# A change to a kernel

A Trainium2 kernel in Tile for eight cores. Each change is traced through the code before it is run; then its result is given, and at the end why.

## The inputs

From the reference program:

~~~python
kernel_name = 'mk_conv_preact_d1_conv_nhwc128_r4_3df941'
_drawn_inputs = setup_float32
def setup_float32(seed: int=0):
    np.random.seed(seed)
    _w = jnp.asarray
    def _rec_inputs():
        import jax
        import jax.numpy as jnp
        _gk = jax.random.key(0)
        x = -0.0003957 + 1 * jax.random.normal(jax.random.fold_in(_gk, 1), (32, 56, 56, 32), jnp.float32)
        return x
    x = _rec_inputs()
    def _L0_conv_setup():
        import jax, jax.numpy as jnp
        import numpy as np
        M_FILTERS = 5
        key = jax.random.key(0)
        ks = jax.random.split(key, 5)
        X = jax.random.normal(ks[0], (32, 56, 56, 32), dtype=jnp.float32)
        W = jax.random.normal(ks[1], (3, 3, 32, 32), dtype=jnp.float32) * 0.1
        beta = jax.random.normal(ks[2], (3,), dtype=jnp.float32)
        v = jax.random.normal(ks[3], (3,), dtype=jnp.float32) * 0.1
        bias = jax.random.normal(ks[4], (3,), dtype=jnp.float32) * 0.1
        return {'X': X, 'W': W, 'beta': beta, 'v': v, 'bias': bias, 'stride': 1}
    _L0_conv_all = _L0_conv_setup()
    _L0_conv_in = {k: v for k, v in _L0_conv_all.items() if k in ('W', 'beta', 'v', 'bias')}
    del _L0_conv_all
    return {'x': x, 'L0_conv_W': _L0_conv_in['W'], 'L0_conv_beta': _L0_conv_in['beta'], 'L0_conv_v': _L0_conv_in['v'], 'L0_conv_bias': _L0_conv_in['bias']}
def setup_float32(seed=0):
    import zlib
    import numpy as np
    out = dict(_drawn_inputs(seed))
    spreads = {}
    factors = {'L0_conv_bias': 34.0}
    for name, (base, spread) in spreads.items():
        noise = np.random.default_rng([zlib.crc32(name.encode()), seed]).standard_normal(out[name].shape)
        drawn = base * np.exp(spread * noise) if base else spread * noise
        out[name] = jnp.asarray(drawn.astype(out[name].dtype))
    for name, factor in factors.items():
        out[name] = (out[name] * factor).astype(out[name].dtype)
    return out
def setup_inputs():
    return {k: jnp.asarray(v).astype(jnp.bfloat16) for k, v in setup_float32(0).items()}
~~~

## The kernel

This version passes the check below.

~~~python
import ml_dtypes
import numpy as np
from concourse import mybir
from concourse.libnrt import PhysicalAddress, get_dma_mask_from_physical, logical_to_physical_core_id
H = 56
C = 32
HW = 28 * C
NB = 7
RP = 112
SLOT = {-1: 0, 6: 1, 7: 8, **{j: j + 2 for j in range(6)}}
ORDER = (6, 0, 1, 2, 3, 4, 5)
NW = 9216.0
NPIX = float(H * H)
EPS = 1e-5 * NPIX / 4
def input_shard_spec():
    return {"x": (("core_a", "core_b", "hbm"), None, None, None)}
def _const_table():
    p = np.arange(128)
    dl = (p[:, None] % 32 == p[None, :] % 32).astype(np.float32)
    g = p // 32
    ident = (p[:, None] == np.arange(128)[None, :]).astype(np.float32)
    smul = np.array([-1.0, -0.5, 0.5, 1.0])[g][:, None]
    coefn = np.array([[-1, 0, 0, 0, 1], [1, -1, 0, 0, 0], [0, 0, 1, -1, 0], [0, 0, 0, 1, -1]])[g]
    coefs = np.array([[2, 0, 0, 0, 2], [-2, 2, 0, 0, 0], [0, 0, -2, 2, 0], [0, 0, 0, -2, 2]])[g]
    sel = np.array([[-1, 0, 0, 0, -1], [1, -1, 0, 0, 0], [0, 0, 1, -1, 0], [0, 0, 0, 1, -1]])[g] * 0.5
    rows = np.array([[0, 0.5, -0.5, 0, 0], [0, 1, -1, 0, 0], [0, -2, 2, 0, 0], [0, 0, 0, 0, 144],
                     [0, 0, 0, 0, -2]])
    rows = np.tile(rows.reshape(1, -1), (128, 1))
    t = np.concatenate([smul, coefn, coefs, sel, rows, ident, dl], 1).astype(np.float32)
    return t.astype(ml_dtypes.bfloat16)
def kernel(tc, ins, outs):
    nc = tc.nc
    bf, f32 = mybir.dt.bfloat16, mybir.dt.float32
    OP, AF, ET = mybir.AluOpType, mybir.ActivationFunctionType, mybir.EngineType
    x, out = ins["x"], outs[0]
    w = ins["L0_conv_W"]
    xi = x.rearrange("i h (s w) c -> i (h s) (w c)", s=2)
    ov = out.rearrange("(r i) h (s w) c -> i (h s) r (w c)", r=8, s=2)
    V, A, T, P = nc.vector, nc.scalar, nc.tensor, nc.gpsimd
    tab = _const_table()
    chunks = (((0, 3), (3, 7), (7, 11), (11, 15), (15, 19), (19, 28)),
              ((0, 7), (7, 11), (11, 15), (15, 19), (19, 23), (23, 28)),
              ((0, 7), (7, 11), (11, 15), (15, 23), (23, 28)), ((0, 7), (7, 15), (15, 23), (23, 28)))
    stores = (((0, 11), (11, 19), (19, 28)),) * 2 + (((0, 15), (15, 28)),) * 2
    with tc.sbuf_pool(name="cst", bufs=1) as cst, tc.sbuf_pool(name="wrk", bufs=2) as wrk, \
            tc.psum_pool(name="pp", bufs=1) as pp:
        def bank(k, shape, dt=f32, name="ps"):
            return pp.tile(shape, dt, name=name, tag=f"b{k}")
        def ctile(shape, dt, name):
            return cst.tile(shape, dt, name=name)
        xs = [ctile([128 if i == 0 else RP, HW], bf, f"x{i}") for i in range(4)]
        wc = ctile([128, 72], bf, "wc")
        wq = ctile([128, 3, 3, C], bf, "wq")
        wi = ctile([128, 3, 3, C], bf, "wi")
        ct = ctile([128, tab.shape[1]], bf, "ct")
        par = ctile([128, 3, 3], bf, "par")
        St = [ctile([128, NB + 2, 116], bf, f"St{i}") for i in range(4)]
        land = [ctile([RP, 8, HW], bf, f"land{i}") for i in range(4)]
        one1 = ctile([128, 1], f32, "one1")
        oneb = ctile([128, 1], bf, "oneb")
        epst = ctile([128, 1], f32, "epst")
        onw = ctile([128, 128], f32, "onw")
        zb = ctile([128, 512], bf, "zb")
        Wt = ctile([128, 3, 6, C], bf, "Wt")
        G = ctile([128, 128], f32, "G")
        NI = ctile([128, 128], bf, "NI")
        BD = ctile([128, 3, 128], bf, "BD")
        SMUL = ct[:, 0:1]
        CN, CS, SEL, SELC, CCN, CCS, KN, KW = (ct[:, 1 + 5 * k:6 + 5 * k] for k in range(8))
        I128 = ct[:, 41:169]
        ident = ct[:RP, 41:41 + RP]
        DL = ct[:, 169:297]
        wqf = wq[:].rearrange("p a b o -> p (a b o)")
        def manual():
            return tc.manual_schedule(engines={ET.PE, ET.DVE, ET.Activation, ET.Pool, ET.SP})
        def kp(i):
            return 128 if i == 0 else RP
        with manual():
            def load(i):
                nc.sync.dma_start(out=xs[i][:RP], in_=xi[i])
            tabd = nc.inline_tensor(tab, name="ctab")
            wif = wi[:].rearrange("p a b o -> p (a b o)").bitcast(f32)
            P.memset(wif[32:64], 0.0)
            P.memset(wif[64:128], 0.0)
            V.memset(xs[0][:].bitcast(f32), 0.0)
            V.memset(zb[:].bitcast(f32), 0.0)
            V.memset(one1[:], 1.0)
            A.activation(out=one1[:], in_=one1[:], func=AF.Sqrt)
            nc.sync.dma_start(out=wc[:], in_=w.rearrange("a b i o -> (a b i o)").rearrange("(p f) -> p f", p=128))
            nc.sync.dma_start(out=ct[:], in_=tabd[:])
            nc.sync.dma_start(out=wi[:32].rearrange("i a b o -> i (a b) o"), in_=w.rearrange("a b i o -> i (a b) o"))
            load(0)
            for k, n in ((1, "L0_conv_v"), (0, "L0_conv_beta"), (2, "L0_conv_bias")):
                nc.sync.dma_start(out=par[:, k], in_=ins[n][:].partition_broadcast(128))
            for i in range(1, 4):
                load(i)
            V.memset(onw[:], 1.0 / NW)
            V.memset(oneb[:], 1.0)
            V.memset(epst[:], 1e-5)
            P.memset(Wt[:], 0.0)
            for i, t in enumerate(St):
                P.memset(t[:, :, 0:2], 0.0)
                P.memset(t[:, :, 114:116], 0.0)
                P.memset(t[:, 0], 0.0)
                P.memset(t[:, 8], 0.0)
                if i == 0:
                    P.tensor_scalar(out=G[:], in0=DL, scalar1=1.0 / NPIX, scalar2=None, op0=OP.mult)
            hv = ctile([128, 3], f32, "hv")
            nbs, bbs = ctile([128, 1], f32, "nbs"), ctile([128, 1], f32, "bbs")
            bb = ctile([128, 2, 3], f32, "bb")
            warm = bank(0, [128, 512], name="warm")
            def spin(n, cols):
                for _ in range(n):
                    T.matmul(warm[:, :cols], zb[:, :128], zb[:, :cols], start=True, stop=True)
            wacc = ctile([128, 2], f32, "wacc")
            wscr = ctile([128, 2, 72], f32, "wscr")
            spin(15, 128)
            V.tensor_scalar(out=wscr[:, 0], in0=wc[:], scalar1=1.0, scalar2=0.0, op0=OP.mult, op1=OP.add,
                            accum_out=wacc[:, 0:1])
            A.activation(out=wscr[:, 1], in_=wc[:], func=AF.Square, accum_out=wacc[:, 1:2])
            pw0 = bank(1, [128, 2], name="pw0")
            T.matmul(pw0[:], onw[:], wacc[:], start=True, stop=True)
            def gram(i, b):
                g = bank(b, [128, 128], name="g")
                for j in range(NB):
                    blk = xs[i][:, j * 128:(j + 1) * 128]
                    T.matmul(g[:, :128], blk, blk, start=j == 0, stop=j == NB - 1)
                return g
            def sums(i, b):
                g = bank(b, [128, 1], name="gs")
                for j in range(NB):
                    T.matmul(g[:], xs[i][:, j * 128:(j + 1) * 128], oneb[:kp(i)], start=j == 0, stop=j == NB - 1)
                return g
            xT = [ctile([128, NB, RP], bf, f"xT{i}") for i in range(4)]
            sx = [ctile([128, 3], f32, f"sx{i}") for i in range(4)]
            mm = [ctile([128, 3], f32, f"m{i}") for i in range(4)]
            tn = [ctile([128, 3], f32, f"tn{i}") for i in range(4)]
            def turn(i, b, k0=0, k1=NB):
                pt = bank(b, [128, k1 - k0, RP], bf, name="pt")
                for k in range(k0, k1):
                    j = ORDER[k]
                    T.transpose(pt[:, k - k0], xs[i][:, j * 128:(j + 1) * 128], ct[:kp(i), 41:41 + RP])
                return pt
            def keep(i, pt):
                A.activation(out=xT[i][:].rearrange("p k r -> p (k r)"), in_=pt[:].rearrange("p k r -> p (k r)"),
                             func=AF.Copy, accum_out=sx[i][:, 0:1])
                if i > 1:
                    A.mul(out=sx[i][:, 2:3], in_=sx[i][:, 0:1], mul=-1.0)
            def diag(i, g):
                scr = wrk.tile([128, 128], bf, name="scr", tag="scr")
                V.scalar_tensor_tensor(out=scr[:], in0=g[:], scalar=EPS, in1=NI[:], op0=OP.add, op1=OP.mult,
                                       accum_out=sx[i][:, 1:2])
            def group(i, b):
                if i == 1:
                    P.tensor_scalar(out=sx[i][:, 2:3], in0=sx[i][:, 0:1], scalar1=-1.0, scalar2=None, op0=OP.mult)
                pg = bank(b, [128, 3], name="pg")
                T.matmul(pg[:], G[:], sx[i][:], start=True, stop=True)
                return pg
            def thr_a(i, pg):
                V.tensor_scalar(out=mm[i][:, 0:1], in0=pg[:, 0:1], scalar1=pg[:, 2:3], scalar2=pg[:, 1:2],
                                op0=OP.mult, op1=OP.max)
            def thr_c(i, pg):
                A.activation(out=mm[i][:, 2:3], in_=pg[:, 1:2], func=AF.Sqrt, bias=mm[i][:, 0:1], scale=-1.0)
            def thr_d(i, pg):
                V.tensor_scalar(out=tn[i][:], in0=hv[:], scalar1=mm[i][:, 2:3], scalar2=pg[:, 0:1], op0=OP.mult,
                                op1=OP.add)
            def above(i, j0, j1, mid=None):
                u = [wrk.tile([128, j1 - j0, RP], bf, name=f"c{k}", tag=f"c{k}{j0}{j1}") for k in range(3)]
                for k in range(3):
                    if mid:
                        mid(k)
                    V.tensor_scalar(out=u[k][:], in0=xT[i][:, j0:j1], scalar1=tn[i][:, k:k + 1], scalar2=None,
                                    op0=OP.is_gt)
                return u
            def steps(i, j0, j1):
                u = [wrk.tile([128, j1 - j0, RP], bf, name=f"u{k}", tag=f"u{k}{j0}{j1}") for k in range(3)]
                for k in range(3):
                    V.tensor_scalar(out=u[k][:], in0=xT[i][:, j0:j1], scalar1=tn[i][:, k:k + 1],
                                    scalar2=b2[:, k:k + 1], op0=OP.is_gt, op1=OP.mult)
                return u
            def levels(i, j0, j1):
                Sd = St[i]
                u = steps(i, j0, j1)
                t = wrk.tile([128, j1 - j0, RP], bf, name="u3", tag=f"u3{j0}{j1}")
                V.scalar_tensor_tensor(out=t[:], in0=u[0][:], scalar=nbs[:], in1=u[1][:], op0=OP.add, op1=OP.add)
                V.tensor_tensor(out=Sd[:, j0 + 1:j1 + 1, 2:114], in0=t[:], in1=u[2][:], op=OP.add)
            def blend(u, j0, j1, b):
                ps = bank(b, [128, j1 - j0, RP], name="ps")
                for k in range(3):
                    T.matmul(ps[:], BD[:, k], u[k][:, j0:j1], start=k == 0, stop=k == 2)
                return ps
            def put(ps, Sd, j0, j1, eng=A):
                o = Sd[:, j0 + 1:j1 + 1, 2:114]
                if eng is A:
                    A.activation(out=o, in_=ps[:], func=AF.Identity, bias=nbs[:], scale=1.0)
                else:
                    V.tensor_scalar(out=o, in0=ps[:], scalar1=nbs[:], scalar2=None, op0=OP.add)
            def side(Sd, slot, h):
                return Sd[:, slot, 2:114].rearrange("p (r s) -> p r s", s=2)[:, :, h]
            def halo_a(Sd, copy=V.tensor_copy):
                copy(out=side(Sd, 0, 1), in_=side(Sd, SLOT[6], 0))
            def halo_b(Sd, copy=V.tensor_copy):
                copy(out=side(Sd, 8, 0), in_=side(Sd, SLOT[0], 1))
            def conv(i, a, b, bk):
                pc = bank(bk, [RP, 512], name="pc")
                n = (b - a) * C
                T.matmul(pc[:, :n], ident, xs[i][:RP, a * C:b * C], start=True, stop=False)
                todo = []
                for dy in range(3):
                    for j in range(-1, NB + 1):
                        lo, hi = max(a, 4 * j - 1), min(b, 4 * j + 5)
                        if lo < hi:
                            todo.append((dy, j, lo, hi))
                for k, (dy, j, lo, hi) in enumerate(todo):
                    p0 = lo - (4 * j - 1)
                    T.matmul(pc[:, (lo - a) * C:(hi - a) * C], St[i][:, SLOT[j], 2 * dy:2 * dy + RP],
                             Wt[:, dy, p0:p0 + hi - lo, :], start=False, stop=k == len(todo) - 1)
                return pc
            def evac(pc, i, a, b):
                A.activation(out=land[i][:, 0, a * C:b * C], in_=pc[:, :(b - a) * C], func=AF.Identity, bias=kc[:RP],
                             scale=1.0)
            pwq = bank(2, [128, 288], name="pwq")
            T.matmul(pwq[:], DL, wi[:].rearrange("p a b o -> p (a b o)"), start=True, stop=True)
            spin(3, 128)
            g0 = gram(0, 3)
            gs0 = sums(0, 4)
            pt0 = turn(0, 5, 0, 4)
            mean = ctile([128, 1], f32, "mean")
            nvar = ctile([128, 1], f32, "nvar")
            std = ctile([128, 1], f32, "std")
            tk = ctile([128, 1], f32, "tk")
            bins, cc_, nz = ctile([128, 2, 5], f32, "bins"), ctile([128, 2, 5], f32, "cc_"), ctile([128, 4], f32, "nz")
            sg, sgc = ctile([128, 3, 3, C], bf, "sg"), ctile([32, 3, 3, C], bf, "sgc")
            zscr = ctile([128, 360], bf, "zscr")
            V.tensor_scalar(out=NI[:], in0=I128, scalar1=-1.0, scalar2=None, op0=OP.mult)
            V.tensor_scalar(out=cc_[:, 1], in0=KW, scalar1=wacc[:, 0:1], scalar2=None, op0=OP.mult)
            V.tensor_scalar(out=nvar[:], in0=pw0[:, 0:1], scalar1=pw0[:, 0:1], scalar2=pw0[:, 1:2],
                            op0=OP.mult, op1=OP.subtract)
            V.tensor_copy(out=mean[:], in_=pw0[:, 0:1])
            A.activation(out=std[:], in_=nvar[:], func=AF.Sqrt, scale=-1.0)
            A.copy(out=wqf, in_=pwq[:])
            V.scalar_tensor_tensor(out=zscr[:, 288:], in0=wc[:], scalar=mean[:], in1=wc[:], op0=OP.is_gt, op1=OP.mult,
                                   accum_out=nz[:, 3:4])
            V.tensor_scalar(out=tk[:], in0=SMUL, scalar1=std[:], scalar2=mean[:], op0=OP.mult, op1=OP.add)
            A.activation(out=wscr[:, 0], in_=wc[:], func=AF.Sign, scale=-1.0, bias=mean[:], accum_out=nz[:, 2:3])
            V.scalar_tensor_tensor(out=cc_[:, 1], in0=CCS, scalar=nz[:, 3:4], in1=cc_[:, 1], op0=OP.mult, op1=OP.add)
            A.activation(out=sg[:].rearrange("p a b o -> p (a b o)"), in_=wqf, func=AF.Sign, scale=-1.0, bias=tk[:],
                         accum_out=nz[:, 0:1])
            V.scalar_tensor_tensor(out=zscr[:, :288], in0=wqf, scalar=tk[:], in1=wqf, op0=OP.is_gt, op1=OP.mult,
                                   accum_out=nz[:, 1:2])
            P.tensor_copy(out=cc_[:, 0], in_=KN)
            P.tensor_scalar(out=cc_[:, 0, 1:3], in0=CCN[:, 1:3], scalar1=nz[:, 2:3], scalar2=None, op0=OP.mult)
            for k in range(3):
                P.tensor_scalar(out=BD[:, k], in0=I128, scalar1=par[:, 0, k:k + 1], scalar2=2.0, op0=OP.mult,
                                op1=OP.mult)
            V.scalar_tensor_tensor(out=bins[:, 1], in0=CS, scalar=nz[:, 1:2], in1=cc_[:, 1], op0=OP.mult, op1=OP.add)
            diag(0, g0)
            A.copy(out=sx[0][:, 0:1], in_=gs0[:])
            A.mul(out=sx[0][:, 2:3], in_=gs0[:], mul=-1.0)
            V.scalar_tensor_tensor(out=bins[:, 0], in0=CN, scalar=nz[:, 0:1], in1=cc_[:, 0], op0=OP.mult, op1=OP.add)
            A.activation(out=sgc[:].rearrange("p a b o -> p (a b o)"), in_=wqf[:32], func=AF.Sign, scale=-1.0,
                         bias=mean[:32])
            b2 = ctile([128, 3], f32, "b2")
            V.tensor_scalar(out=hv[:], in0=par[:, 1], scalar1=-1.0, scalar2=0.5, op0=OP.mult, op1=OP.add)
            V.tensor_scalar(out=bb[:, 1], in0=par[:, 0], scalar1=-1.0, scalar2=0.0, op0=OP.mult, op1=OP.add,
                            accum_out=nbs[:])
            V.scalar_tensor_tensor(out=bb[:, 0], in0=par[:, 0], scalar=1.0, in1=par[:, 2], op0=OP.mult, op1=OP.mult,
                                   accum_out=bbs[:])
            pg0 = group(0, 2)
            pn = bank(1, [128, 2, 5], name="pn")
            T.matmul(pn[:], onw[:], bins[:], start=True, stop=True)
            A.copy(out=xT[0][:, 0:4], in_=pt0[:])
            ptb = turn(0, 0, 4, 7)
            pt1 = turn(1, 6)
            g1 = gram(1, 3)
            g2 = gram(2, 4)
            rr, ff, al = ctile([128, 5], f32, "rr"), ctile([128, 5], f32, "ff"), ctile([128, 2], f32, "al")
            fs = ctile([128, 2, 5], f32, "fs")
            Dm, Dc = ctile([128, 128], bf, "Dm"), ctile([32, 128], bf, "Dc")
            kc = ctile([128, 1], f32, "kc")
            thr_a(0, pg0)
            V.reciprocal(rr[:], pn[:, 0])
            V.tensor_tensor(out=ff[:], in0=pn[:, 1], in1=rr[:], op=OP.mult)
            P.tensor_tensor(out=kc[:], in0=ff[:, 4:5], in1=bbs[:], op=OP.mult)
            V.tensor_scalar(out=b2[:], in0=par[:, 0], scalar1=2.0, scalar2=None, op0=OP.mult)
            V.scalar_tensor_tensor(out=fs[:, 0], in0=ff[:], scalar=1.0, in1=SEL, op0=OP.mult, op1=OP.mult,
                                   accum_out=al[:, 0:1])
            V.scalar_tensor_tensor(out=fs[:, 1], in0=ff[:], scalar=1.0, in1=SELC, op0=OP.mult, op1=OP.mult,
                                   accum_out=al[:, 1:2])
            thr_c(0, pg0)
            A.copy(out=xT[0][:, 4:], in_=ptb[:])
            V.tensor_scalar(out=Dm[:], in0=DL, scalar1=al[:, 0:1], scalar2=None, op0=OP.mult)
            thr_d(0, pg0)
            V.tensor_scalar(out=Dc[:], in0=DL[:32], scalar1=al[:32, 1:2], scalar2=None, op0=OP.mult)
            keep(1, pt1)
            pw = bank(1, [128, 3, 3, C], name="pw")
            T.matmul(pw[:], Dm[:], sg[:, :, ::-1], start=True, stop=False)
            T.matmul(pw[:], Dc[:], sgc[:, :, ::-1], start=False, stop=True)
            u = above(0, 0, 4)
            for q in range(4):
                r = slice(32 * q, 32 * q + 32)
                A.copy(out=Wt[r, :, q:q + 3], in_=pw[r])
            ps0 = bank(7, [128, 2, RP], name="ps0")
            ps1 = bank(2, [128, 2, RP], name="ps1")
            for k in range(3):
                T.matmul(ps0[:], BD[:, k], u[k][:, 0:2], start=k == 0, stop=k == 2)
                T.matmul(ps1[:], BD[:, k], u[k][:, 2:4], start=k == 0, stop=k == 2)
            pt2 = turn(2, 5)
            ub = []
            def mid(k):
                if k == 1:
                    diag(1, g1)
                    put(ps0, St[0], 0, 2, V)
                elif k == 2:
                    halo_a(St[0])
            u = above(0, 4, 7, mid)
            pg = group(1, 3)
            put(ps1, St[0], 2, 4)
            keep(2, pt2)
            thr_a(1, pg)
            thr_c(1, pg)
            def out(i, k, b, mid=None):
                c = chunks[i][k]
                pc = conv(i, *c, b)
                if mid:
                    mid()
                evac(pc, i, *c)
            ps = bank(6, [128, 3, RP], name="ps")
            for k in range(3):
                if k == 2:
                    out(0, 0, 0)
                T.matmul(ps[:], BD[:, k], u[k][:], start=k == 0, stop=k == 2)
            put(ps, St[0], 4, 7, V)
            out(0, 1, 1)
            out(0, 2, 7)
            thr_d(1, pg)
            halo_b(St[0])
            ua = above(1, 0, 4)
            out(0, 3, 2)
            out(0, 4, 0)
            diag(2, g2)
            pg = group(2, 3)
            psa = blend(ua, 0, 4, 5)
            ub = above(1, 4, 7)
            thr_a(2, pg)
            thr_c(2, pg)
            thr_d(2, pg)
            put(psa, St[1], 0, 4)
            halo_a(St[1], A.copy)
            out(0, 5, 1)
            levels(2, 0, 7)
            halo_a(St[2])
            halo_b(St[2])
            out(1, 0, 2)
            out(1, 1, 0)
            psb = blend(ub, 0, 3, 6)
            put(psb, St[1], 4, 7)
            halo_b(St[1], A.copy)
            g3 = gram(3, 4)
            pt3 = turn(3, 5)
            diag(3, g3)
            out(1, 2, 7, lambda: keep(3, pt3))
            out(1, 3, 2)
            out(1, 4, 0)
            pg = group(3, 3)
            out(1, 5, 1)
            thr_a(3, pg)
            thr_c(3, pg)
            thr_d(3, pg)
            levels(3, 0, 7)
            halo_a(St[3])
            halo_b(St[3])
            n = 0
            for i in range(2, 4):
                for k in range(len(chunks[i])):
                    out(i, k, (7, 2, 0, 1)[n % 4])
                    n += 1
        sends = [[[(c[0] * C, c[1] * C) for c in chunks[i] if a <= c[0] < b] for a, b in stores[i]] for i in range(4)]
        pieces = [(i, st[0][0], st[-1][1], st) for i in range(4) for st in sends[i]]
        with tc.collective(replica_groups=[list(range(8))], shared_outs=[t[:, 1:] for t in land], sems=len(pieces)) as cc:
            for arm in tc.SwitchCoreId([ET.Pool, ET.SP], n=512):
                r = arm.logical % 8
                me = arm.pa.phys
                if r == 0:
                    cc.wait_entry_barrier(synchronizes=[t[:, 1:] for t in land])
                    srcs = [logical_to_physical_core_id(arm.logical + s, arm.node_id_4, trn_type="TRN2")
                            for s in range(1, 8)]
                    inc = sum(bin(get_dma_mask_from_physical(s, me)).count("1") for s in srcs)
                    for k, (i, f0, f1, st) in enumerate(pieces):
                        cc.wait_inc(cc.sems[k], inc * len(st), acquire=[land[i][:, 1:, f0:f1]])
                        nc.sync.dma_start(out=ov[i, :, :, f0:f1], in_=land[i][:, :, f0:f1])
                else:
                    dst = logical_to_physical_core_id(arm.logical - r, arm.node_id_4, trn_type="TRN2")
                    pa = PhysicalAddress.from_phys(dst, node_id=arm.node_id_4)
                    m = get_dma_mask_from_physical(me, dst)
                    for k, (i, _, _, st) in enumerate(pieces):
                        for f0, f1 in st:
                            cc.remote_dma(land[i][:, r, f0:f1], land[i][:, 0, f0:f1], remote_sem=cc.sems[k],
                                          pid=pa.pnc, routing_id=pa.rid, dma_engine_mask=m)
~~~

## The check

Each version is built for the chip and then run in the instruction-level simulator with its race detector on. The run must end, and the outputs must be finite and agree with the reference within bounds. A version can fail by a data race, a semaphore race, a deadlock, NaN or inf, wrong values, a read of memory that it has not written, or a refusal by the build. The simulator fills memory that was never written with NaN and refuses most reads of bytes that still belong to an earlier tile. Tile gives a tile its slot at its first write; tiles of one tag take their slots in the order in which the code first writes them, while other ready work may be reordered; a deadlock over slots is found when the kernel is built.

## Change 1, to the kernel above

~~~diff
--- before.py
+++ after.py
@@ -38,7 +38,7 @@
     ov = out.rearrange("(r i) h (s w) c -> i (h s) r (w c)", r=8, s=2)
     V, A, T, P = nc.vector, nc.scalar, nc.tensor, nc.gpsimd
     tab = _const_table()
-    chunks = (((0, 3), (3, 7), (7, 11), (11, 15), (15, 19), (19, 28)),
+    chunks = (((0, 3), (3, 7), (7, 11), (11, 15), (15, 19), (19, 23), (23, 28)),
               ((0, 7), (7, 11), (11, 15), (15, 19), (19, 23), (23, 28)),
               ((0, 7), (7, 11), (11, 15), (15, 23), (23, 28)), ((0, 7), (7, 15), (15, 23), (23, 28)))
     stores = (((0, 11), (11, 19), (19, 28)),) * 2 + (((0, 15), (15, 28)),) * 2
@@ -216,9 +216,12 @@
                     T.matmul(pc[:, (lo - a) * C:(hi - a) * C], St[i][:, SLOT[j], 2 * dy:2 * dy + RP],
                              Wt[:, dy, p0:p0 + hi - lo, :], start=False, stop=k == len(todo) - 1)
                 return pc
-            def evac(pc, i, a, b):
-                A.activation(out=land[i][:, 0, a * C:b * C], in_=pc[:, :(b - a) * C], func=AF.Identity, bias=kc[:RP],
-                             scale=1.0)
+            def evac(pc, i, a, b, eng=A):
+                o, p = land[i][:, 0, a * C:b * C], pc[:, :(b - a) * C]
+                if eng is A:
+                    A.activation(out=o, in_=p, func=AF.Identity, bias=kc[:RP], scale=1.0)
+                else:
+                    V.tensor_scalar(out=o, in0=p, scalar1=kc[:RP], scalar2=None, op0=OP.add)
             pwq = bank(2, [128, 288], name="pwq")
             T.matmul(pwq[:], DL, wi[:].rearrange("p a b o -> p (a b o)"), start=True, stop=True)
             spin(3, 128)
@@ -306,64 +309,66 @@
                 T.matmul(ps0[:], BD[:, k], u[k][:, 0:2], start=k == 0, stop=k == 2)
                 T.matmul(ps1[:], BD[:, k], u[k][:, 2:4], start=k == 0, stop=k == 2)
             pt2 = turn(2, 5)
-            ub = []
+            pg = group(1, 3)
             def mid(k):
                 if k == 1:
                     diag(1, g1)
                     put(ps0, St[0], 0, 2, V)
                 elif k == 2:
                     halo_a(St[0])
+                    thr_a(1, pg)
             u = above(0, 4, 7, mid)
-            pg = group(1, 3)
             put(ps1, St[0], 2, 4)
+            thr_c(1, pg)
             keep(2, pt2)
-            thr_a(1, pg)
-            thr_c(1, pg)
-            def out(i, k, b, mid=None):
+            diag(2, g2)
+            thr_d(1, pg)
+            def out(i, k, b, mid=None, eng=A):
                 c = chunks[i][k]
                 pc = conv(i, *c, b)
                 if mid:
                     mid()
-                evac(pc, i, *c)
+                evac(pc, i, *c, eng)
             ps = bank(6, [128, 3, RP], name="ps")
             for k in range(3):
                 if k == 2:
-                    out(0, 0, 0)
+                    out(0, 0, 0, eng=V)
                 T.matmul(ps[:], BD[:, k], u[k][:], start=k == 0, stop=k == 2)
             put(ps, St[0], 4, 7, V)
             out(0, 1, 1)
             out(0, 2, 7)
-            thr_d(1, pg)
+            ua = above(1, 0, 4)
             halo_b(St[0])
-            ua = above(1, 0, 4)
             out(0, 3, 2)
             out(0, 4, 0)
-            diag(2, g2)
-            pg = group(2, 3)
             psa = blend(ua, 0, 4, 5)
             ub = above(1, 4, 7)
+            put(psa, St[1], 0, 4)
+            halo_a(St[1], A.copy)
+            out(0, 5, 1)
+            out(0, 6, 7)
+            psb = blend(ub, 0, 3, 6)
+            put(psb, St[1], 4, 7)
+            halo_b(St[1], A.copy)
+            out(1, 0, 2)
+            out(1, 1, 0)
+            pg = group(2, 3)
             thr_a(2, pg)
             thr_c(2, pg)
             thr_d(2, pg)
-            put(psa, St[1], 0, 4)
-            halo_a(St[1], A.copy)
-            out(0, 5, 1)
-            levels(2, 0, 7)
+            levels(2, 0, 4)
             halo_a(St[2])
+            levels(2, 4, 7)
             halo_b(St[2])
-            out(1, 0, 2)
-            out(1, 1, 0)
-            psb = blend(ub, 0, 3, 6)
-            put(psb, St[1], 4, 7)
-            halo_b(St[1], A.copy)
+            out(1, 2, 1)
+            out(1, 3, 7)
             g3 = gram(3, 4)
             pt3 = turn(3, 5)
             diag(3, g3)
-            out(1, 2, 7, lambda: keep(3, pt3))
-            out(1, 3, 2)
-            out(1, 4, 0)
+            keep(3, pt3)
+            out(1, 4, 2)
+            out(1, 5, 0)
             pg = group(3, 3)
-            out(1, 5, 1)
             thr_a(3, pg)
             thr_c(3, pg)
             thr_d(3, pg)
@@ -373,7 +378,7 @@
             n = 0
             for i in range(2, 4):
                 for k in range(len(chunks[i])):
-                    out(i, k, (7, 2, 0, 1)[n % 4])
+                    out(i, k, (1, 7, 2, 0)[n % 4])
                     n += 1
         sends = [[[(c[0] * C, c[1] * C) for c in chunks[i] if a <= c[0] < b] for a, b in stores[i]] for i in range(4)]
         pieces = [(i, st[0][0], st[-1][1], st) for i in range(4) for st in sends[i]]
@@ -382,13 +387,17 @@
                 r = arm.logical % 8
                 me = arm.pa.phys
                 if r == 0:
+                    for i, _, f1, _ in pieces[:2]:
+                        f0 = 0 if f1 == pieces[0][2] else pieces[0][2]
+                        nc.sync.dma_start(out=ov[i, :, 0, f0:f1], in_=land[i][:, 0, f0:f1])
                     cc.wait_entry_barrier(synchronizes=[t[:, 1:] for t in land])
                     srcs = [logical_to_physical_core_id(arm.logical + s, arm.node_id_4, trn_type="TRN2")
                             for s in range(1, 8)]
                     inc = sum(bin(get_dma_mask_from_physical(s, me)).count("1") for s in srcs)
                     for k, (i, f0, f1, st) in enumerate(pieces):
                         cc.wait_inc(cc.sems[k], inc * len(st), acquire=[land[i][:, 1:, f0:f1]])
-                        nc.sync.dma_start(out=ov[i, :, :, f0:f1], in_=land[i][:, :, f0:f1])
+                        r0 = 1 if k < 2 else 0
+                        nc.sync.dma_start(out=ov[i, :, r0:, f0:f1], in_=land[i][:, r0:, f0:f1])
                 else:
                     dst = logical_to_physical_core_id(arm.logical - r, arm.node_id_4, trn_type="TRN2")
                     pa = PhysicalAddress.from_phys(dst, node_id=arm.node_id_4)
~~~

### Trace

1. The diff in its own order.
- `chunks[0]`: (19, 28) becomes (19, 23), (23, 28), so image 0 has seven chunks. This touches `sends` and `pieces`.
- `evac` gains `eng`; the V branch reads `pc` and `kc` and writes `land`.
- `pg = group(1, 3)` (bank tag b3) moves above `def mid`, and `thr_a(1, pg)` moves into `mid(2)`.
- `thr_c(1, pg)`, `diag(2, g2)` (bank b4) and `thr_d(1, pg)` move earlier; `out` gains `eng`, and `out(0, 0, 0, eng=V)` uses it.
- `above(1, 0, 4)` now precedes `halo_b(St[0])`. The outs of image 1, `psb`, `group(2, 3)` and `keep(3, pt3)` are reordered, and `levels(2, ...)` is split into 0..4 and 4..7 (new tags `u*04`, `u*47`).
- The last loop's banks become (1, 7, 2, 0).
- Core 0 stores its own row of two pieces early; the later stores start at `r0`.

2. Chunks and semaphores. With `stores[0]` = (0,11), (11,19), (19,28), the groups for image 0 hold 3, 2 and 2 chunks. Sender and receiver both use the same `pieces`: the sender loops over `st`, and the receiver waits `inc * len(st)`. The third piece has two sends and waits `2 * inc`. The counts agree.

3. Early stores. `pieces[0]` is (0, 0, 352, ...) and `pieces[1]` is (0, 352, 608, ...). In the new loop f1 = 352 gives f0 = 0, and f1 = 608 gives f0 = 352. They store row 0, and with `r0 = 1` for k < 2 the later stores take rows 1..7. For k = 2 onward `r0 = 0`. No output row is left out or written twice. Row 0 lies outside `t[:, 1:]`, so no peer writes it.

4. `evac` on V: input is fp32 PSUM `[112, n]`, output is bf16 SBUF, and the scalar is `kc[:RP]`, an fp32 `[112, 1]`. There is one PSUM tensor input, which the Trainium skill allows for VectorE. `kc` is written by `P.tensor_tensor` earlier. This is legal.

5. The moved `group(1, 3)`. What must exist when it is traced? Its lines are:
`P.tensor_scalar(out=sx[i][:, 2:3], in0=sx[i][:, 0:1], ...)`
`pg = bank(b, [128, 3], name="pg")`
`T.matmul(pg[:], G[:], sx[i][:], start=True, stop=True)`
The matmul reads all three columns of `sx[1]`. Column 0 is written by `keep(1, pt1)`, which comes earlier. Column 2 is written by the Pool line. Column 1 has one writer, `accum_out=sx[i][:, 1:2]` in `diag(1, g1)`.

6. Where does `diag(1, g1)` stand now? It is called inside `mid` at `k == 1`, and `mid` runs only through `u = above(0, 4, 7, mid)`. In the new order `pg = group(1, 3)` comes first, then `def mid`, then `above`. At k = 0 nothing of `diag` runs; at k = 1 `diag(1, g1)` runs, after the matmul has been recorded. In the old text `group(1, 3)` stood after `above`, so column 1 was written by then. Now the matmul reads a column of `sx[1]` that no earlier line writes: `sx` comes from `ctile`, with no memset of it anywhere.

7. The bank under the same call. `g1 = gram(1, 3)` holds tag b3, and pool `pp` has `bufs=1`. `pg` also takes tag b3. A slot passes on only once all accessors of the earlier tile are done, and the last accessor of `g1` is `diag(1, g1)`, which reads `in0=g[:]`. Can `diag` run before the `pg` matmul and free the slot? `diag` writes `sx[1][:, 1:2]`, which the matmul reads earlier in code order, so `diag` is ordered behind the matmul as a write after a read. The matmul in turn waits for b3, held by `g1` until `diag` has read it.
The chain is: `pg` matmul → release of `g1` → `diag(1, g1)` → `pg` matmul. It closes on itself.

8. Does any other order break the circle? No other bank is offered, since `bank(3, ...)` names tag b3 with one slot. The PE, DVE, Activation, Pool and SP streams are under `manual_schedule`, so code order holds there, and even free reordering could not remove the read-then-write edge on `sx[1]`. The circle exists on every schedule.

9. Remaining bank moves, briefly. `diag(2, g2)` follows `gram(2, 4)`, and `gram(3, 4)` comes later: b4 is clean. `pt2` (b5) is read by `keep(2, pt2)` before `psa` takes b5; `put(psa, ...)` precedes `pt3`. `psb` (b6) follows `put(ps, ...)`. `group(2, 3)` follows `thr_d(1, pg)`, the last read of the earlier `pg`. The outs on 7, 2, 0 and 1 are each evacuated before the bank's next conv in code order.

10. `levels(2, 0, 4)` writes St slots 1..4, so `halo_a(St[2])` reads slot `SLOT[6]` = 1 after its write; `halo_b` reads slot 2, also written. The new wrk tags grow by about 12 KiB per partition, with `land` at 56 KiB the largest item: small against 208 KiB.

11. Weighing. The one fault is the early `group(1, 3)`. It has two faces: a read of the unwritten `sx[1]` column 1, which would show only once the matmul ran, and the slot circle over b3, which keeps that matmul from ever being placed. A deadlock over slots is found at build time, ahead of any simulated read, so it should be met first. The unwritten read is the second choice. The forecast is a deadlock over bank b3 between `g1` and `pg`.

Verdict before the run: it deadlocks (chance of passing: 3 in 100).

### Result

The version deadlocked.

~~~text
concourse.bass_interp.DeadlockException: Deadlock detected!
Tile pg_357 (needed by I-358, InstMatmult from kernel.py::157) is waiting for a slot of tag 'b3' of pool 'pp' (bufs=1); all of that tag's slots are held by g_291.
If the tiles on a line above must be live at the same time, raise bufs= for their tag or give some of them another tag.
Core 0, ins I-364, InstTensorScalarPtr from kernel.py::151 deadlocked waiting for instruction I-358, InstMatmult from kernel.py::157 to complete in instruction I-364
Core 0, ins I-365, InstTensorScalarPtr from kernel.py::197 deadlocked waiting for instruction I-364, InstTensorScalarPtr from kernel.py::151 to start in instruction I-365
Core 0, ins I-366, InstTensorScalarPtr from kernel.py::172 deadlocked waiting for instruction I-365, InstTensorScalarPtr from kernel.py::197 to start in instruction I-366
Core 0, ins I-367, InstTensorCopy from kernel.py::201 deadlocked waiting for instruction I-365, InstTensorScalarPtr from kernel.py::197 to complete in instruction I-367
Core 0, ins I-367, InstTensorCopy from kernel.py::201 deadlocked waiting for instruction I-366, InstTensorScalarPtr from kernel.py::172 to start in instruction I-367
Core 0, ins I-368, InstTensorScalarPtr from kernel.py::160 deadlocked waiting for instruction I-358, InstMatmult from kernel.py::157 to complete in instruction I-368
Core 0, ins I-368, InstTensorScalarPtr from kernel.py::160 deadlocked waiting for instruction I-367, InstTensorCopy from kernel.py::201 to start in instruction I-368
Core 0, ins I-369, InstTensorScalarPtr from kernel.py::172 deadlocked waiting for instruction I-368, InstTensorScalarPtr from kernel.py::160 to start in instruction I-369
Core 0, ins I-371, InstActivation from kernel.py::163 deadlocked waiting for instruction I-368, InstTensorScalarPtr from kernel.py::160 to complete in instruction I-371
Core 0, ins I-371, InstActivation from kernels/tile_own_c8
~~~

## Trying a fix

Steps 5 to 8 hold the fault: I-358 (line 157) is the matmul needing pg_357 on b3, and I-364 (line 151) is diag(1, g1), the last reader of g_291. The repair must put diag(1, g1) before group(1, 3); placing it directly before keeps the early group. The message's cut tail is not needed.

~~~diff
--- before.py
+++ after.py
@@ -310,8 +310,8 @@
                 T.matmul(ps1[:], BD[:, k], u[k][:, 2:4], start=k == 0, stop=k == 2)
             pt2 = turn(2, 5)
+            diag(1, g1)
             pg = group(1, 3)
             def mid(k):
                 if k == 1:
-                    diag(1, g1)
                     put(ps0, St[0], 0, 2, V)
                 elif k == 2:
~~~

diag(1, g1) now waits only for gram(1, 3) and NI, both earlier, so column 1 of sx[1] is written and b3 is free before the matmul of group(1, 3). thr_a(1, pg) in mid(2) then waits for a matmul that needs nothing later on the vector engine. No space is added. The groups for images 2 and 3 already follow their diag. The remaining risk is the early row-0 stores ahead of the entry barrier, which the deadlock hid; their ranges are disjoint. Chance of passing: 88 in 100.

The patched version passed the check.

The pass confirms the cause. The patch cures the fault: `diag(1, g1)` writes column 1 and finishes with `g1` before `group(1, 3)`, and the early group stays. It gives up one order: the first comparison of `above(0, 4, 7, mid)` now stands behind `diag`. The forecast's "waits only for" is too narrow, since `diag` also stands behind `above(0, 0, 4)` on the vector engine. Moving `group(1, 3)` and `thr_a(1, pg)` after `above` would also serve, but takes back their early place. The patched version was not run on a chip.

## Why change 1 failed

The rule, from the code and the message: a one-slot tag passes on only after the last accessor of the earlier tile, and an instruction that writes what an earlier one in code order reads must follow that read. Before the change, `group(1, 3)` followed `above`, so `diag(1, g1)` had already run inside `mid`, which kept both orders in the same direction.

On a chip. The build stops while the instructions are being ordered, so no program exists and nothing reaches a chip.

The trace in hindsight. The forecast of a deadlock was right. Steps 5 to 7 decided it, and they hold. Recounted: sends per piece of image 0 are 3, 2 and 2; the new `wrk` tags take 12544 bytes, about 12 KiB; `land` takes 57344 bytes, 56 KiB.

The second fault named, the matmul's read of unwritten `sx[1]` column 1, is in the code but was never reached. The patched version does not have it, since `diag` now precedes `group`. That version keeps the chunk, early-store and bank changes, so the check accepts those too.

To carry over. When a call that allocates from a one-slot tag is moved earlier, look for the last accessor of that tag's previous tile, including calls deferred inside a callback such as `mid`. Check that it waits for nothing that needs the new tile, neither through data nor through the order of its engine, and that every writer of the moved call's inputs still comes first. A tag with more slots has the same circle once all of them are held by tiles whose last accessor waits for something that needs the new tile.
